# A change to a kernel

A Trainium2 kernel in Tile for eight cores. Each change is traced through the code before it is run; then its result is given, and at the end why.

## The inputs

From the reference program:

~~~python
kernel_name = 'mk_hybrid_d1_jaxref_r8_95f911'
~~~

The reference program's inputs, by name, type and shape, before any split over the cores:

~~~text
L0_attn_a_x: bfloat16 [2, 1024, 128]
L0_attn_a_W_kv_down: bfloat16 [128, 128]
L0_attn_a_W_k_up: bfloat16 [128, 128]
L0_attn_a_W_v_up: bfloat16 [128, 128]
L0_attn_a_W_q: bfloat16 [128, 128]
L0_attn_a_W_q_rope: bfloat16 [128, 32]
L0_attn_a_W_k_rope: bfloat16 [128, 32]
L0_attn_a_W_o: bfloat16 [128, 128]
L0_attn_b_qkv_weights: bfloat16 [128, 384]
L0_ffn_router_w: bfloat16 [8, 128]
L0_ffn_w1: bfloat16 [8, 128, 512]
L0_ffn_b1: bfloat16 [8, 512]
L0_ffn_w2: bfloat16 [8, 512, 128]
L0_ffn_b2: bfloat16 [8, 128]
~~~

## The kernel

This version passes the check below. Parts that the changes do not touch are left out, as marked.

~~~python
import numpy as np
import ml_dtypes
from concourse import mybir
import concourse.bass as bass
BF = mybir.dt.bfloat16
F32 = mybir.dt.float32
AF = mybir.ActivationFunctionType
ALU = mybir.AluOpType
AX = mybir.AxisListType
EPS = 1e-5
CAP = 257
GROUPS = [list(range(8))]
def input_shard_spec():
    return {"L0_attn_a_x": ("core_a", None, None)}
def _bf(a):
    return np.ascontiguousarray(np.asarray(a, dtype=np.float32).astype(ml_dtypes.bfloat16))
def _constants():
    p = np.arange(128)
    ident = np.eye(128)
    s2 = np.zeros((128, 128))
    for a in range(2):
        for b in range(2):
            for r in range(32):
                s2[64 + 32 * a + r, 64 + 32 * b + r] = 1
    m127 = np.eye(128)
    m127[127, :] = -1
    m127[:, 127] = 0
    blk = (p[:, None] // 64 == p[None, :] // 64) * 1.0
    hma = np.where(p[:, None] < 64, (p[:, None] // 8 == np.arange(8)[None, :]), 1.0)
    hmb = (p[:, None] % 16 == np.arange(16)[None, :]) * 1.0
    cst = np.concatenate([ident, s2, m127, blk, hma, hmb], axis=1)
    inv = 1.0 / 10000.0 ** (np.arange(0, 32, 2, dtype=np.float32) / 32)
    inv = inv.astype(np.float32)
    f = np.concatenate([inv, inv])
    def table(t, head):
        ang = (t.astype(np.float32)[None, :] * f[:, None]).astype(np.float32)
        return np.concatenate([np.full((64, len(t)), head), np.cos(ang), np.sin(ang)], axis=0)
    kt = table(np.arange(1024), 1.0)
    m = np.arange(256)
    per_core, causal = [], []
    for c in range(4):
        t = 128 * (m // 32) + 4 * (m % 32) + c
        causal.append(np.concatenate([(np.arange(1024)[None, :] <= t[128 * a:128 * a + 128][:, None]) * 1.0 for a in range(2)], axis=1))
        mask = (p[:, None] <= 4 * np.arange(32)[None, :] + c) * 1.0
        pick = (p[:, None] < 16) * (p[:, None] % 8 == 2 * c + p[None, :] // 64) * 1.0
        own = (p[:, None] == 4 * np.arange(32)[None, :] + c) * 1.0
        per_core.append(np.concatenate([table(t, 0.0), mask, pick, own], axis=1))
# ... lines 48 to 53 left out
def kernel(tc, ins, outs):
# ... lines 55 to 58 left out
    cst_d = nc.inline_tensor(cst_np, name="cst")
# ... lines 60 to 66 left out
    with tc.sbuf_pool(name="sb", bufs=1) as sb, \
# ... lines 68 to 71 left out
        def t(shape, dt, name):
            return sb.tile(shape, dt, name=name)
        def w(shape, dt, name, bufs=2):
            return wk.tile(shape, dt, name=name, bufs=bufs)
        def ps(shape, dt=F32):
            return sm.tile(shape, dt, name="ps")
        def psbig(shape, dt=F32):
            return big.tile(shape, dt, name="pb")
        early = [True]
        def ph(shape, dt=F32):
            return psbig(shape, dt) if early[0] else ps(shape, dt)
        V, A, P, PE = nc.vector, nc.scalar, nc.gpsimd, nc.tensor
        xb = t([128, 8, 128], BF, "xb")
        xv = x[0].rearrange("(a p) d -> p a d", p=128)
        cst = t([128, 536], BF, "cst_s")
# ... lines 87 to 93 left out
        A.dma_start(out=wd[:], in_=ins["L0_attn_a_W_kv_down"][:, :])
        A.dma_start(out=cst[:], in_=cst_d[:, :])
        zer = t([128, 512], BF, "zer")
        V.memset(zer[:], 0.0)
        epst = t([128, 1], F32, "epst")
        V.memset(epst[:], EPS)
        dum = t([128, 1], F32, "dum")
        P.dma_start(out=wq[:, 0:128], in_=ins["L0_attn_a_W_q"][:, :])
        P.dma_start(out=wq[:, 128:160], in_=ins["L0_attn_a_W_q_rope"][:, :])
        A.dma_start(out=fr[:, 0:128], in_=ins["L0_attn_a_W_k_up"][:, :])
        A.activation(out=dum[:], in_=epst[:], func=AF.Sqrt)
        A.dma_start(out=fr[:, 128:160], in_=ins["L0_attn_a_W_k_rope"][:, :])
        A.dma_start(out=fr[:, 192:320], in_=ins["L0_attn_a_W_v_up"][:, :])
# ... lines 107 to 111 left out
        wo = t([128, 128], BF, "wo")
# ... lines 113 to 118 left out
        nc.sync.dma_start(out=w1[0:127, :, :], in_=w1d[:, 0:127, :].rearrange("e d h -> d e h"))
        nc.sync.dma_start(out=w1[127:128, :, :], in_=ins["L0_ffn_b1"][:, :].unsqueeze(0))
        nc.sync.dma_start(out=w1b[:], in_=w1d[:, 127:128, :].rearrange("e o h -> o e h").broadcast_to([127, 8, 512]))
        wqkv = t([128, 384], BF, "wqkv")
        nc.sync.dma_start(out=wqkv[:], in_=ins["L0_attn_b_qkv_weights"][:, :])
        tril = t([128, 2, 1024], BF, "tril")
        nc.sync.dma_start(out=tril[:], in_=ca_d[bass.ds(c, 1), :, :].rearrange("o p (a f) -> p (o a) f", a=2))
        w2 = t([128, 8, 4, 128], BF, "w2")
        nc.sync.dma_start(out=w2[:], in_=ins["L0_ffn_w2"][:, :, :].rearrange("e (k p) d -> p e k d", k=4))
        b2 = t([1, 8, 128], BF, "b2")
        nc.sync.dma_start(out=b2[:], in_=ins["L0_ffn_b2"][:, :].unsqueeze(0))
        ident, s2, m127, blk = (cst[:, 128 * i:128 * i + 128] for i in range(4))
        hmas, hmbs = cst[:, 512:520], cst[:, 520:536]
        mask, pick, own = pc[:, 256:288], pc[0:16, 288:416], pc[:, 416:448]
        wqa = t([128, 2, 128], BF, "wqa")
        wqr = t([128, 128], BF, "wqr")
        P.memset(wqa[:], 0.0)
        P.memset(wqr[:], 0.0)
        va = t([128, 8, 16, 9], BF, "va")
        P.memset(va[:, :, :, 8:9], 1.0)
        hma = t([128, 8, 128], BF, "hma")
        hmb = t([128, 16, 128], BF, "hmb")
        ones = t([128, 128], BF, "ones")
        identf = t([128, 128], F32, "identf")
        onesf = t([128, 128], F32, "onesf")
        pt = [t([128, 4, 16, 128], BF, "pt0"), t([128, 8, 16, 128], BF, "pt1")]
        zf = [t([128, 128], BF, f"zf{i}") for i in range(2)]
        nh = t([128, 4], F32, "nh")
        V.memset(nh[:], -0.5)
        def rstd(mv, n, name):
            ve = w([128, n], F32, "ve" + name)
            V.tensor_scalar_add(ve[:], mv[:, :, 1], EPS)
            r = w([128, n], F32, "rs" + name)
            P.tensor_tensor(r[:], ve[:], nh[:, 0:n], ALU.pow)
            return r
        def stats(srcs, name):
            n = len(srcs)
            st = w([128, n, 6], F32, "st" + name)
            mv = w([128, n, 2], F32, "mv" + name)
            for a, s in enumerate(srcs):
                V.bn_stats(st[:, a, :], s)
            for a in range(n):
                V.bn_aggr(mv[:, a, :], st[:, a, :])
            return mv
        warm = psbig([128, 512])
        def fill(n, dst=None):
            for _ in range(n):
                PE.matmul((warm if dst is None else dst)[:], lhsT=zer[:, 0:128], rhs=zer[:], start=True, stop=True)
# ... lines 167 to 178 left out
        A.activation(out=sd[:], in_=mv0[:, :, 1], func=AF.Sqrt, bias=epst[:])
# ... lines 180 to 183 left out
        A.activation(out=dum[:], in_=sd[:, 0:1], func=AF.Exp)
# ... lines 185 to 193 left out
        ka = t([128, 2, 1024], BF, "ka")
        zo = t([128, 2, 128], BF, "zo")
        qa = [t([128, 2, 8, 128], BF, f"qa{i}") for i in range(2)]
        zz = [t([128, 4, 128], BF, f"zz{q}") for q in range(2)]
        def z_norm(q, mv, r, a, eng):
            eng.tensor_scalar(zz[q][:, a, :], xb[:, 4 * q + a, :], mv[:, a, 0:1], r[:, a:a + 1], ALU.subtract, ALU.mult)
        def own_z(hf, eng_copy):
# ... lines 201 to 210 left out
        def q_sum(hf, pr, eng_copy):
# ... lines 212 to 218 left out
            return qb
        def q_expand(hf, qb, u, g=None):
            for gg in (range(2) if g is None else (g,)):
                V.tensor_mul(qa[hf][:, gg, :, 64 * u:64 * u + 64], qb[:, gg, 64 * u:64 * u + 64].unsqueeze(1).broadcast_to([128, 8, 64]), hma[:, :, 0:64])
# ... lines 223 to 227 left out
        def k_rest(g):
            kp = ph([128, 384])
            PE.matmul(kp[:], lhsT=wka[:, g, :], rhs=ztA[:, 128:512], start=True, stop=True)
            V.tensor_mul(ka[:, g, 128:512], kp[:], kt[:, 128:512])
# ... lines 232 to 240 left out
        def v_proj(q, eng_copy):
            vp = ph([128, 4, 128])
            for a in range(4):
                J = 4 * q + a
                PE.matmul(vp[:, a, :], lhsT=ztA[:, 128 * J:128 * J + 128], rhs=wva[:], start=True, stop=True)
            eng_copy(va[:, 4 * q:4 * q + 4, :, 0:8], vp[:].rearrange("p a (h f) -> p a h f", h=16))
        def drain(*gens):
            live = list(gens)
            while live:
                live = [g for g in live if next(g, StopIteration) is not StopIteration]
# ... lines 251 to 280 left out
        wkb = t([128, 8, 2, 32], BF, "wkb")
        def pool_late():
            P.tensor_copy(identf[:], ident)
            P.tensor_copy(hmb[:], hmbs.unsqueeze(2).broadcast_to([128, 16, 128]))
            P.tensor_copy(wqb[:].rearrange("d (b h) -> d b h", b=8), wqkv[:, 0:128].rearrange("d (h b) -> d b h", b=8))
            P.memset(wkb[:], 0.0)
            for par in range(2):
                P.tensor_copy(wkb[:, :, par, 16 * par:16 * par + 16], wqkv[:, 128:256].rearrange("d (h j) -> d j h", j=8))
        early[0] = False
        class Attn:
            def __init__(self, k_lhsT, q_rhs, scale, pre=None):
                self.k, self.q, self.scale, self.pre = k_lhsT, q_rhs, scale, pre
                self.units = []
                for hf in range(2):
                    b = 4 * hf
                    tri = [("p", b, 0), ("p", b, 2), ("p", b + 1, 2), ("s", b + 1, b + 3), ("p", b + 2, 2)]
                    full = [("p", J, il) for J in range(b) for il in (0, 2)]
                    done = [[], [b], [], [b + 1], [b + 2, b + 3]] + [[J] if il else [] for _, J, il in full]
                    for (kind, J, o), d in zip(tri + full, done):
                        if kind == "p":
                            msk = [(J, o)] if J == b + o else []
                            self.units.append((hf, ("p", J, o, 0), [], []))
                            self.units.append((hf, ("p", J, o, 1), msk, d))
                        else:
                            self.units.append((hf, ("s", J, J - b, 0), [(J, J - b)], []))
                            self.units.append((hf, ("s", o, o - b, 0), [(o, o - b)], d))
                self.acc = [None, None]
                self.bank = [None, None]
                self.n = [0, 0]
            def front(self, idx):
                hf, (kind, J, o, g), _, _ = self.units[idx]
                P_ = pt[hf]
                if kind == "p":
                    s = psbig([128, 8, 64])
                    PE.matmul(s[:], lhsT=self.k(g, J), rhs=self.q(hf, g, 32 * o, 64), start=True, stop=True)
                    A.activation(out=P_[:, J, 8 * g:8 * g + 8, 32 * o:32 * o + 64], in_=s[:], func=AF.Exp, scale=self.scale)
                else:
                    s = psbig([128, 16, 32])
                    for g in range(2):
                        PE.matmul(s[:, 8 * g:8 * g + 8, :], lhsT=self.k(g, J), rhs=self.q(hf, g, 32 * o, 32), start=True, stop=True)
                    A.activation(out=P_[:, J, :, 32 * o:32 * o + 32], in_=s[:], func=AF.Exp, scale=self.scale)
            def domask(self, idx):
                hf, _, msk, _ = self.units[idx]
                for JJ, il in msk:
                    sl = pt[hf][:, JJ, :, 32 * il:32 * il + 32]
                    V.tensor_mul(sl, sl, mask.unsqueeze(1).broadcast_to([128, 16, 32]))
            def back(self, idx):
                hf, _, _, dn = self.units[idx]
                nJ = 4 if hf == 0 else 8
                for J in dn:
                    if self.acc[hf] is None:
                        self.bank[hf] = ph([128, 512])
                        self.acc[hf] = self.bank[hf][:, 0:144].rearrange("p (h f) -> p h f", h=16)
                    acc = self.acc[hf]
                    first = self.n[hf] == 0
                    self.n[hf] += 1
                    for h in range(16):
                        PE.matmul(acc[:, h, :], lhsT=pt[hf][:, J, h, :], rhs=va[:, J, h, :], start=(first and h == 0), stop=(self.n[hf] == nJ), skip_group_check=True)
                return self.n[hf] == nJ and dn
            def run(self, sides, post):
                N = len(self.units)
                self.av = 0
                for idx in range(N):
                    self.front(idx)
                    if idx > 1:
                        self.domask(idx - 2)
                    if idx % 2:
                        sides[:] = [g for g in sides if next(g, StopIteration) is not StopIteration]
                    lag = 6 if idx < 20 else 4 if idx < 28 else 3
                    while self.av <= idx - lag:
                        if self.back(self.av):
                            sides.append(post(0))
                        self.av += 1
                for idx in range(N - 2, N):
                    self.domask(idx)
                drain(*sides)
        rT = t([128, 8], BF, "rT")
        xr = [t([128, 128], F32, f"xr{i}") for i in range(2)]
        x2 = [t([128, 128], F32, f"x2{i}") for i in range(2)]
        def router_weights():
            tpr = ps([128, 8], BF)
            PE.transpose(tpr[:], rw[:], ident[0:8, 0:8])
            rT0 = t([128, 8], BF, "rT0")
            V.tensor_copy(rT0[:], tpr[:])
            yield
            rp2 = ps([128, 8])
            PE.matmul(rp2[:], lhsT=m127, rhs=rT0[:], start=True, stop=True)
            V.tensor_scalar_mul(rT[:], rp2[:], 0.5)
            yield
        def w1_prep():
            for e in range(8):
                V.tensor_sub(w1[0:127, e], w1[0:127, e], w1b[:, e])
                yield
        base_e = t([128, 1], F32, "base_e")
        V.memset(base_e[:], float(np.e))
        fl = t([1, 4], mybir.dt.int32, "fl")
        GE = (mybir.EngineType.PE, mybir.EngineType.DVE, mybir.EngineType.Pool, mybir.EngineType.SP, mybir.EngineType.Activation)
        def guard_start(acc, slot):
            ok = w([128, 16], F32, "ok")
            V.tensor_scalar(ok[:], acc[:, :, 8], 1e-15, None, ALU.is_ge)
            okb = w([128, 16], BF, "okb")
            V.scalar_tensor_tensor(okb[:], acc[:, :, 8], 1e25, ok[:], ALU.is_le, ALU.mult)
            return okb
        def guard_count(okb, slot):
            cn = ps([128, 16])
            PE.matmul(cn[:], lhsT=ones[:], rhs=okb[:], start=True, stop=True)
            cs = w([1, 1], F32, "cs")
            V.tensor_reduce(cs[:], cn[0:1, :], axis=AX.X, op=ALU.add)
            V.tensor_scalar(fl[0:1, slot:slot + 1], cs[:], 2047.5, None, ALU.is_lt)
        fb_s = t([128, 1024], F32, "fb_s")
        fb_n = t([128, 1024], F32, "fb_n")
        fb_p = t([128, 1024], BF, "fb_p")
        fb_t = t([128, 8, 128], BF, "fb_t")
        fb_m = t([128, 4], F32, "fb_m")
        def safe_attention(bank, hf, q_of, k_of, nheads, v_of, ob_of, scale, neg):
            n = 4 + 4 * hf
            L = 128 * n
            with tc.For_i(0, nheads, iteration_sync="staggered") as h:
                for u in range(n // 4):
                    cols = slice(512 * u, 512 * u + 512)
                    PE.matmul(bank[:], lhsT=q_of(h), rhs=k_of(cols), start=True, stop=True)
                    V.scalar_tensor_tensor(fb_s[:, cols], bank[:], scale, tril[:, hf, cols], ALU.mult, ALU.mult)
                    V.tensor_scalar(fb_n[:, cols], tril[:, hf, cols], neg, -neg, ALU.mult, ALU.add)
                    V.tensor_add(fb_s[:, cols], fb_s[:, cols], fb_n[:, cols])
                V.tensor_reduce(fb_m[:, 0:1], fb_s[:, 0:L], axis=AX.X, op=ALU.max)
                V.tensor_scalar(fb_s[:, 0:L], fb_s[:, 0:L], fb_m[:, 0:1], -200.0, ALU.subtract, ALU.max)
                P.tensor_tensor(fb_n[:, 0:L], base_e[:].broadcast_to([128, L]), fb_s[:, 0:L], ALU.pow)
                V.tensor_copy(fb_p[:, 0:L], fb_n[:, 0:L])
                V.tensor_reduce(fb_m[:, 1:2], fb_p[:, 0:L], axis=AX.X, op=ALU.add)
                V.reciprocal(fb_m[:, 2:3], fb_m[:, 1:2])
                for u in range(n // 4):
                    for J in range(4):
                        PE.matmul(bank[:, 128 * J:128 * J + 128], lhsT=fb_p[:, 128 * (4 * u + J):128 * (4 * u + J) + 128], rhs=ident, start=True, stop=True)
                    V.tensor_copy(fb_t[:, 4 * u:4 * u + 4], bank[:].rearrange("p (j q) -> p j q", j=4))
                for J in range(n):
                    PE.matmul(bank[:, 0:8], lhsT=fb_t[:, J, :], rhs=v_of(J, h), start=(J == 0), stop=(J == n - 1))
                V.tensor_scalar_mul(ob_of(h), bank[:, 0:8], fb_m[:, 2:3])
        class Moe:
            def __init__(self, tag):
                self.tag = tag
                self.zT = [None, None]
                self.sc = t([128, 2, 8], F32, "sc" + tag)
                self.SCT = [t([16, 8, 128], BF, f"SCT{tag}{i}") for i in range(2)]
                self.s0 = t([128, 512], F32, "s0" + tag)
                self.y = [None, None]
                self.bc = [None, None]
            def norm1(self, hf, src, tag="m"):
                self.mv = stats([src[:]], tag)
                self.r = rstd(self.mv, 1, tag)
            def norm2(self, hf, src):
                V.tensor_scalar(zf[hf][:, 0:127], src[:, 0:127], self.mv[:, 0, 0:1], self.r[:, 0:1], ALU.subtract, ALU.mult)
            def front(self, hf, src, slot, okb, fallback):
                guard_count(okb, slot)
                self.norm1(hf, src)
                yield
                self.norm2(hf, src)
                flag = nc.values_load(fl[0:1, slot:slot + 1], engines=GE, min_val=0, max_val=1)
                with tc.If(flag > 0, preferred_fallthrough_block=False):
                    fallback()
                    self.norm1(hf, src, "f")
                    self.norm2(hf, src)
                yield
                tz = ps([128, 128], BF)
                PE.transpose(tz[:], zf[hf][:], ident)
                self.zT[hf] = w([128, 128], BF, "zT")
                V.tensor_copy(self.zT[hf][:], tz[:])
                yield
                lp = ps([128, 8])
                PE.matmul(lp[:], lhsT=self.zT[hf][:], rhs=rT[:], start=True, stop=True)
                nm = w([128, 1], F32, "nm")
                V.tensor_reduce(nm[:], lp[:], axis=AX.X, op=ALU.max, negate=True)
                th = w([128, 8], F32, "th")
                A.activation(out=th[:], in_=lp[:], func=AF.Tanh, bias=nm[:])
                yield
                V.tensor_scalar(th[:], th[:], -1.0, 1.0, ALU.mult, ALU.add)
                V.reciprocal(th[:], th[:])
                ex = w([128, 8], F32, "ex")
                sm_ = w([128, 1], F32, "sm_")
                e2 = w([128, 8], F32, "e2")
                V.tensor_scalar(e2[:], th[:], 2.0, -8.0, ALU.mult, ALU.add, accum_out=sm_[:])
                V.tensor_scalar(ex[:], th[:], 2.0, -1.0, ALU.mult, ALU.add)
                V.reciprocal(sm_[:], sm_[:])
                hl = w([128, 16], BF, "hl")
                V.tensor_scalar_mul(hl[:, 0:8], ex[:], sm_[:, 0:1])
                V.scalar_tensor_tensor(hl[:, 8:16], ex[:], sm_[:, 0:1], hl[:, 0:8], ALU.mult, ALU.subtract)
                yield
                tl = ps([16, 128], BF)
                PE.transpose(tl[:], hl[:], ident)
                hT = w([16, 128], BF, "hT")
                V.tensor_copy(hT[:], tl[:])
                with tc.collective(replica_groups=GROUPS, shared_outs=[self.SCT[hf][:]], sems=1) as cc:
                    inc = cc.remote_dma_broadcast_einops(self.SCT[hf][:], hT[:], remote_sem=cc.sems[0], repeat="R p f -> S p R f")
                    cc.wait_inc(cc.sems[0], inc, acquire=[self.SCT[hf][:]])
                V.tensor_add(self.sc[:, hf, :], hl[:, 0:8], hl[:, 8:16])
                yield
            def spread(self, hf):
                if hf == 0:
                    yield
                    yield
                bc = ps([128, 4, 128])
                PE.matmul(bc[:], lhsT=pick, rhs=self.SCT[hf][:, bass.ds(r0, 4), :], start=True, stop=True)
                if hf == 0:
                    V.tensor_copy(self.s0[:], bc[:].rearrange("p a f -> p (a f)"))
                self.bc[hf] = bc
                yield
            def search(self):
                q = 1.0 / 64
                junk = w([128, 512], BF, "junk")
                junka = w([128, 512], BF, "junka")
                cand = cf[:, 0:1]
                lo = late = None
                for rnd in range(3):
                    cd = w([128, 1], F32, "cd")
                    ca = w([128, 1], F32, "ca")
                    V.tensor_scalar(junk[:], self.s0[:], cand, None, ALU.is_ge, ALU.add, accum_out=cd[:])
                    A.activation(out=junka[:], in_=self.bc[1][:].rearrange("p a f -> p (a f)"), func=AF.Sign, scale=-1.0, bias=cand, accum_out=ca[:])
                    if late is not None:
                        late()
# ... lines 499 to 519 left out
                            def late():
                                V.scalar_tensor_tensor(lp2[:], cf[:, 7:9], lo2[:, 0:1], rl[:], ALU.mult, ALU.add)
# ... lines 522 to 531 left out
                TH = w([128, 8, 2], F32, "TH")
# ... lines 533 to 540 left out
            def ffn(self, hf):
                gs = {}
                self.y[hf] = [None, None]
                def first(e):
                    h = psbig([128, 4, 128])
                    for k in range(4):
                        PE.matmul(h[:, k, :], lhsT=w1[:, e, 128 * k:128 * k + 128], rhs=self.zT[hf][:], start=True, stop=True)
                    gs[e] = w([128, 4, 128], BF, "g", bufs=4)
                    A.activation(out=gs[e][:], in_=h[:], func=AF.Gelu)
                def second(e):
                    q = e // 4
                    if self.y[hf][q] is None:
                        self.y[hf][q] = psbig([128, 4, 128])
                        PE.matmul(self.y[hf][q][:], lhsT=ones[0:1, :], rhs=b2[:, 4 * q:4 * q + 4, :], start=True, stop=False, skip_group_check=True)
                    for k in range(4):
                        PE.matmul(self.y[hf][q][:, e % 4, :], lhsT=gs[e][:, k, :], rhs=w2[:, e, k, :], start=False, stop=(e % 4 == 3 and k == 3), skip_group_check=True)
                for e in range(8):
                    first(e)
                    if e > 1:
                        second(e - 2)
                    if e:
                        yield
                second(6)
                yield
                second(7)
                yield
            def residual(self):
                self.sum = [ps([128, 128]) for _ in range(2)]
                for hf in range(2):
                    PE.matmul(self.sum[hf][:], lhsT=identf[:], rhs=xr[hf][:], start=True, stop=False)
            def scale(self, hf, split):
                tm = w([128, 4, 128], BF, "tma")
                for e in range(split, 8):
                    A.activation(out=tm[:, e - 4, :], in_=self.y[hf][1][:, e - 4, :], func=AF.Copy, scale=self.gate[:, hf, e:e + 1])
                return tm
            def combine(self, hf, tma, split):
                tm = w([128, 5, 128], BF, "tm")
                V.tensor_mul(tm[:, 0:4, :], self.y[hf][0][:], self.gate[:, hf, 0:4].unsqueeze(2).broadcast_to([128, 4, 128]))
                for e in range(4, split):
                    V.tensor_scalar_mul(tm[:, e, :], self.y[hf][1][:, e - 4, :], self.gate[:, hf, e:e + 1])
                rows = [tm[:, e, :] for e in range(split)] + [tma[:, e - 4, :] for e in range(split, 8)]
                for n, row in enumerate(rows):
                    PE.matmul(self.sum[hf][:], lhsT=ident, rhs=row, start=False, stop=(n == 7))
        def layer(att, sides, normalize, tag, fillers):
            moe = Moe(tag)
            def post(hf):
                acc = att.acc[hf]
                rec = w([128, 16], F32, "rec")
                V.reciprocal(rec[:], acc[:, :, 8])
                okb = guard_start(acc, hf)
                yield from normalize(hf, acc, rec, moe, okb)
                if hf == 0:
                    yield from moe.spread(0)
            att.run(sides, post)
            f0 = moe.ffn(0)
            next(f0)
            for k in range(att.av, len(att.units)):
                att.back(k)
            p1 = post(1)
            f1 = moe.ffn(1)
            ff = [f0, f1]
            def more():
                for f in ff:
                    if next(f, StopIteration) is not StopIteration:
                        return
            for n in fillers:
                next(p1, None)
                for _ in range(n):
                    more()
            drain(p1)
            more()
            drain(moe.spread(1))
            se = moe.search()
            for _ in range(3):
                next(se)
                more()
                next(se)
            drain(f0, f1)
            A.activation(out=dum[:], in_=epst[:], func=AF.Exp)
            drain(se)
            return moe
        SCA = 1.0 / float(np.sqrt(40.0))
        attA = Attn(lambda g, J: ka[:, g, 128 * J:128 * J + 128], lambda hf, g, lo_, n: qa[hf][:, g, :, lo_:lo_ + n], SCA)
        def normA(hf, acc, rec, moe, okb):
            ob = w([128, 16, 8], BF, "ob")
            V.tensor_mul(ob[:], acc[:, :, 0:8], rec[:].unsqueeze(2).broadcast_to([128, 16, 8]))
            yield
            oT = w([128, 128], BF, "oT")
            def turn():
                to = ps([128, 128], BF)
                PE.transpose(to[:], ob[:].rearrange("p h f -> p (h f)"), ident)
                V.tensor_copy(oT[:], to[:])
            def project(x1):
                for i in range(4):
                    PE.matmul(x1[32 * i:32 * i + 32, :], lhsT=own, rhs=xb[:, 4 * hf + i, :], start=True, stop=False, skip_group_check=True)
                PE.matmul(x1, lhsT=oT[:], rhs=wo[:], start=False, stop=True, skip_group_check=True)
                V.tensor_copy(xr[hf][:], x1)
            def fallback():
                bank = psbig([128, 512])
                for g in range(2):
                    safe_attention(
                        bank, hf, lambda h: qa[hf][:, g, bass.ds(h, 1), :].rearrange("p o q -> p (o q)"),
                        lambda cols: ka[:, g, cols], 8,
                        lambda J, h: va[:, J, bass.ds(h + 8 * g, 1), 0:8].rearrange("p o f -> p (o f)"),
                        lambda h: ob[:, bass.ds(h + 8 * g, 1), :].rearrange("p o f -> p (o f)"), SCA, 1e30)
                PE.matmul(bank[:, 0:128], lhsT=ob[:].rearrange("p h f -> p (h f)"), rhs=ident, start=True, stop=True)
                V.tensor_copy(oT[:], bank[:, 0:128])
                project(bank[:, 128:256])
            turn()
            yield
            project(ps([128, 128])[:])
            yield from moe.front(hf, xr[hf], hf, okb, fallback)
        def startup_rest():
            k_rest(1)
            v_proj(0, A.copy)
            z_trans(1, A.copy)
            own_z(1, V.tensor_copy)
            yield
            pr1 = q_proj(1)
            k_proj(1, 0)
            yield
            qb1 = q_sum(1, pr1, V.tensor_copy)
            k_proj(1, 1)
            yield
            q_expand(1, qb1, 0)
            v_proj(1, A.copy)
            yield
            q_expand(1, qb1, 1)
            yield
            yield from router_weights()
            pool_late()
            yield from w1_prep()
        moeA = layer(attA, [startup_rest()], normA, "a", (1, 1, 2, 2, 1, 1, 2, 1))
        qB = [t([128, 16, 128], BF, f"qB{i}") for i in range(2)]
        zB = t([128, 1024], BF, "zB")
        zbt = [t([128, 128], BF, f"zbt{i}") for i in range(2)]
        zall = [t([128, 8, 128], BF, f"zall{i}") for i in range(2)]
        def to_b():
            moeA.residual()
            wt = psbig([128, 512])
            fill(6, wt)
            splits = (4, 4)
            tma = [moeA.scale(hf, splits[hf]) for hf in range(2)]
            for hf in range(2):
                moeA.combine(hf, tma[hf], splits[hf])
            fill(3, wt)
            sm2, r, mv = moeA.sum, [None, None], [None, None]
            for hf in range(2):
                mv[hf] = stats([sm2[hf][:]], f"b{hf}")
                r[hf] = rstd(mv[hf], 1, f"b{hf}")
                A.copy(x2[hf][:], sm2[hf][:])
            fill(4, wt)
            with tc.collective(replica_groups=GROUPS, shared_outs=[zall[0][:], zall[1][:]], sems=2) as cc:
                inc = []
                for hf in range(2):
                    zb = w([128, 128], BF, "zb")
                    V.tensor_scalar(zb[:], sm2[hf][:], mv[hf][:, 0, 0:1], r[hf][:, 0:1], ALU.subtract, ALU.mult)
                    tz = psbig([128, 128], BF)
                    PE.transpose(tz[:], zb[:], ident)
                    V.tensor_copy(zbt[hf][:], tz[:])
                    inc.append(cc.remote_dma_broadcast_einops(zall[hf][:], zbt[hf][:], remote_sem=cc.sems[hf], repeat="R p f -> S p R f"))
                for hf in range(2):
# ... lines 703 to 713 left out
        kB = t([128, 8, 128], BF, "kB")
        kp0 = ps([128, 128])
        for hf in range(2):
# ... lines 717 to 722 left out
        for hf in range(2):
# ... lines 724 to 730 left out
        def v_b(q, eng_copy):
            vp = ps([128, 4, 128])
            for a in range(4):
                J = 4 * q + a
                PE.matmul(vp[:, a, :], lhsT=zB[:, 128 * J:128 * J + 128], rhs=wqkv[:, 256:384], start=True, stop=True)
            eng_copy(va[:, 4 * q:4 * q + 4, :, 0:8], vp[:].rearrange("p a (h f) -> p a h f", h=16))
        def rest_b():
            k_b(1, V.tensor_copy)
            yield
            v_b(0, V.tensor_copy)
            yield
            k_b(2, V.tensor_copy)
            k_b(3, V.tensor_copy)
            yield
            q_b1()
            k_b(4, V.tensor_copy)
            yield
            k_b(5, V.tensor_copy)
            k_b(6, V.tensor_copy)
            yield
            k_b(7, V.tensor_copy)
            v_b(1, V.tensor_copy)
            yield
        def q_b1():
            qp = ps([128, 128])
            PE.matmul(qp[:], lhsT=wqb[:], rhs=zbt[1][:], start=True, stop=True)
            qb = w([128, 128], BF, "qbB")
            V.tensor_copy(qb[:], qp[:])
            V.tensor_mul(qB[1][:], qb[:].unsqueeze(1).broadcast_to([128, 16, 128]), hmb[:])
        SCB = 1.0 / float(np.sqrt(8.0))
        attB = Attn(lambda g, J: kB[:, J, :], lambda hf, g, lo_, n: qB[hf][:, 8 * g:8 * g + 8, lo_:lo_ + n], SCB)
        def normB(hf, acc, rec, moe, okb):
            of = w([128, 16, 8], F32, "of")
            V.tensor_mul(of[:], acc[:, :, 0:8], rec[:].unsqueeze(2).broadcast_to([128, 16, 8]))
            def add():
                V.tensor_add(xr[hf][:], x2[hf][:], of[:].rearrange("p h f -> p (h f)"))
            def fallback():
                safe_attention(
                    psbig([128, 512]), hf, lambda h: qB[hf][:, bass.ds(h, 1), :].rearrange("p o q -> p (o q)"),
                    lambda cols: kB[:].rearrange("p j f -> p (j f)")[:, cols], 16,
                    lambda J, h: va[:, J, bass.ds(h, 1), 0:8].rearrange("p o f -> p (o f)"),
                    lambda h: of[:, bass.ds(h, 1), :].rearrange("p o f -> p (o f)"), SCB, 1e9)
                add()
            add()
            yield from moe.front(hf, xr[hf], 2 + hf, okb, fallback)
        moeB = layer(attB, [rest_b()], normB, "b", (3, 1, 2, 2, 2, 1))
        fo = [t([128, 128], BF, f"fo{i}") for i in range(2)]
        fin = [t([128, 8, 128], BF, f"fin{i}") for i in range(2)]
        moeB.residual()
        splits = (4, 4)
        tma = [moeB.scale(hf, splits[hf]) for hf in range(2)]
        for hf in range(2):
            moeB.combine(hf, tma[hf], splits[hf])
        with tc.collective(replica_groups=GROUPS, shared_outs=[fin[0][:], fin[1][:]], sems=2) as cc:
            inc = []
            for hf in range(2):
                V.tensor_copy(fo[hf][:], moeB.sum[hf][:])
                inc.append(cc.remote_dma_broadcast_einops(fin[hf][:], fo[hf][:], remote_sem=cc.sems[hf], repeat="R p f -> S p R f"))
            for hf in range(2):
                cc.wait_inc(cc.sems[hf], inc[hf], acquire=[fin[hf][:]])
        for hf in range(2):
# ... lines 792 to 795 left out
~~~

## The check

Each version is built for the chip and then run in the instruction-level simulator with its race detector on. The run must end, and the outputs must be finite and agree with the reference within bounds. A version can fail by a data race, a semaphore race, a deadlock, NaN or inf, wrong values, a read of memory that it has not written, or a refusal by the build. The simulator fills memory that was never written with NaN and refuses most reads of bytes that still belong to an earlier tile. Tile gives a tile its slot at its first write; tiles of one tag take their slots in the order in which the code first writes them, while other ready work may be reordered; a deadlock over slots is found when the kernel is built.

## Change 1, to the kernel above

~~~diff
--- before.py
+++ after.py
@@ -22,13 +22,11 @@
         for b in range(2):
             for r in range(32):
                 s2[64 + 32 * a + r, 64 + 32 * b + r] = 1
-    m127 = np.eye(128)
-    m127[127, :] = -1
-    m127[:, 127] = 0
+    mid = np.eye(128) - 1.0 / 128
     blk = (p[:, None] // 64 == p[None, :] // 64) * 1.0
     hma = np.where(p[:, None] < 64, (p[:, None] // 8 == np.arange(8)[None, :]), 1.0)
     hmb = (p[:, None] % 16 == np.arange(16)[None, :]) * 1.0
-    cst = np.concatenate([ident, s2, m127, blk, hma, hmb], axis=1)
+    cst = np.concatenate([ident, s2, mid, blk, hma, hmb], axis=1)
     inv = 1.0 / 10000.0 ** (np.arange(0, 32, 2, dtype=np.float32) / 32)
     inv = inv.astype(np.float32)
     f = np.concatenate([inv, inv])
@@ -127,7 +125,7 @@
         nc.sync.dma_start(out=w2[:], in_=ins["L0_ffn_w2"][:, :, :].rearrange("e (k p) d -> p e k d", k=4))
         b2 = t([1, 8, 128], BF, "b2")
         nc.sync.dma_start(out=b2[:], in_=ins["L0_ffn_b2"][:, :].unsqueeze(0))
-        ident, s2, m127, blk = (cst[:, 128 * i:128 * i + 128] for i in range(4))
+        ident, s2, mid, blk = (cst[:, 128 * i:128 * i + 128] for i in range(4))
         hmas, hmbs = cst[:, 512:520], cst[:, 520:536]
         mask, pick, own = pc[:, 256:288], pc[0:16, 288:416], pc[:, 416:448]
         wqa = t([128, 2, 128], BF, "wqa")
@@ -351,8 +349,6 @@
                         if self.back(self.av):
                             sides.append(post(0))
                         self.av += 1
-                for idx in range(N - 2, N):
-                    self.domask(idx)
                 drain(*sides)
         rT = t([128, 8], BF, "rT")
         xr = [t([128, 128], F32, f"xr{i}") for i in range(2)]
@@ -364,7 +360,7 @@
             V.tensor_copy(rT0[:], tpr[:])
             yield
             rp2 = ps([128, 8])
-            PE.matmul(rp2[:], lhsT=m127, rhs=rT0[:], start=True, stop=True)
+            PE.matmul(rp2[:], lhsT=mid, rhs=rT0[:], start=True, stop=True)
             V.tensor_scalar_mul(rT[:], rp2[:], 0.5)
             yield
         def w1_prep():
@@ -375,18 +371,20 @@
         V.memset(base_e[:], float(np.e))
         fl = t([1, 4], mybir.dt.int32, "fl")
         GE = (mybir.EngineType.PE, mybir.EngineType.DVE, mybir.EngineType.Pool, mybir.EngineType.SP, mybir.EngineType.Activation)
-        def guard_start(acc, slot):
+        def guard_start(rec, cn):
             ok = w([128, 16], F32, "ok")
-            V.tensor_scalar(ok[:], acc[:, :, 8], 1e-15, None, ALU.is_ge)
+            V.tensor_scalar(ok[:], rec[:], 1e-25, None, ALU.is_ge)
             okb = w([128, 16], BF, "okb")
-            V.scalar_tensor_tensor(okb[:], acc[:, :, 8], 1e25, ok[:], ALU.is_le, ALU.mult)
-            return okb
-        def guard_count(okb, slot):
-            cn = ps([128, 16])
-            PE.matmul(cn[:], lhsT=ones[:], rhs=okb[:], start=True, stop=True)
+            V.scalar_tensor_tensor(okb[:], rec[:], 1e15, ok[:], ALU.is_le, ALU.mult)
+            PE.matmul(cn, lhsT=ones[:], rhs=okb[:], start=True, stop=True, skip_group_check=True)
+        def guard_end(cn, slot):
             cs = w([1, 1], F32, "cs")
             V.tensor_reduce(cs[:], cn[0:1, :], axis=AX.X, op=ALU.add)
             V.tensor_scalar(fl[0:1, slot:slot + 1], cs[:], 2047.5, None, ALU.is_lt)
+        def guarded(slot, body):
+            flag = nc.values_load(fl[0:1, slot:slot + 1], engines=GE, min_val=0, max_val=1, skip_runtime_bounds_check_because="a comparison's 0 or 1")
+            with tc.If(flag > 0, preferred_fallthrough_block=False):
+                body()
         fb_s = t([128, 1024], F32, "fb_s")
         fb_n = t([128, 1024], F32, "fb_n")
         fb_p = t([128, 1024], BF, "fb_p")
@@ -415,55 +413,54 @@
                 for J in range(n):
                     PE.matmul(bank[:, 0:8], lhsT=fb_t[:, J, :], rhs=v_of(J, h), start=(J == 0), stop=(J == n - 1))
                 V.tensor_scalar_mul(ob_of(h), bank[:, 0:8], fb_m[:, 2:3])
+        def mm_(shape):
+            return ps(shape)[:]
         class Moe:
             def __init__(self, tag):
                 self.tag = tag
-                self.zT = [None, None]
+                self.zT = [t([128, 128], BF, f"zT{tag}{i}") for i in range(2)]
+                self.hl = [t([128, 16], BF, f"hl{tag}{i}") for i in range(2)]
                 self.sc = t([128, 2, 8], F32, "sc" + tag)
                 self.SCT = [t([16, 8, 128], BF, f"SCT{tag}{i}") for i in range(2)]
                 self.s0 = t([128, 512], F32, "s0" + tag)
                 self.y = [None, None]
                 self.bc = [None, None]
-            def norm1(self, hf, src, tag="m"):
-                self.mv = stats([src[:]], tag)
-                self.r = rstd(self.mv, 1, tag)
-            def norm2(self, hf, src):
-                V.tensor_scalar(zf[hf][:, 0:127], src[:, 0:127], self.mv[:, 0, 0:1], self.r[:, 0:1], ALU.subtract, ALU.mult)
-            def front(self, hf, src, slot, okb, fallback):
-                guard_count(okb, slot)
-                self.norm1(hf, src)
+            def chain(self, hf, src, logits, mm, slot=None, rec=None, sfx=""):
+                lp, cn = logits()
+                mv = stats([src[:]], "m" + sfx)
+                r = rstd(mv, 1, "m" + sfx)
+                nm = w([128, 1], F32, "nm" + sfx)
+                V.tensor_reduce(nm[:], lp, axis=AX.X, op=ALU.max, negate=True)
+                if slot is not None:
+                    guard_start(rec, cn)
                 yield
-                self.norm2(hf, src)
-                flag = nc.values_load(fl[0:1, slot:slot + 1], engines=GE, min_val=0, max_val=1)
-                with tc.If(flag > 0, preferred_fallthrough_block=False):
-                    fallback()
-                    self.norm1(hf, src, "f")
-                    self.norm2(hf, src)
-                yield
-                tz = ps([128, 128], BF)
-                PE.transpose(tz[:], zf[hf][:], ident)
-                self.zT[hf] = w([128, 128], BF, "zT")
-                V.tensor_copy(self.zT[hf][:], tz[:])
-                yield
-                lp = ps([128, 8])
-                PE.matmul(lp[:], lhsT=self.zT[hf][:], rhs=rT[:], start=True, stop=True)
-                nm = w([128, 1], F32, "nm")
-                V.tensor_reduce(nm[:], lp[:], axis=AX.X, op=ALU.max, negate=True)
-                th = w([128, 8], F32, "th")
-                A.activation(out=th[:], in_=lp[:], func=AF.Tanh, bias=nm[:])
+                nr = w([128, 1], F32, "nr" + sfx)
+                V.tensor_mul(nr[:], nm[:], r[:])
+                th = w([128, 8], F32, "th" + sfx)
+                A.activation(out=th[:], in_=lp, func=AF.Tanh, bias=nr[:], scale=r[:, 0:1])
+                V.tensor_scalar(zf[hf][:, 0:127], src[:, 0:127], mv[:, 0, 0:1], r[:, 0:1], ALU.subtract, ALU.mult)
+                if slot is not None:
+                    guard_end(cn, slot)
                 yield
                 V.tensor_scalar(th[:], th[:], -1.0, 1.0, ALU.mult, ALU.add)
                 V.reciprocal(th[:], th[:])
-                ex = w([128, 8], F32, "ex")
-                sm_ = w([128, 1], F32, "sm_")
-                e2 = w([128, 8], F32, "e2")
+                ex = w([128, 8], F32, "ex" + sfx)
+                sm_ = w([128, 1], F32, "sm_" + sfx)
+                e2 = w([128, 8], F32, "e2" + sfx)
                 V.tensor_scalar(e2[:], th[:], 2.0, -8.0, ALU.mult, ALU.add, accum_out=sm_[:])
                 V.tensor_scalar(ex[:], th[:], 2.0, -1.0, ALU.mult, ALU.add)
                 V.reciprocal(sm_[:], sm_[:])
-                hl = w([128, 16], BF, "hl")
+                hl = self.hl[hf]
                 V.tensor_scalar_mul(hl[:, 0:8], ex[:], sm_[:, 0:1])
                 V.scalar_tensor_tensor(hl[:, 8:16], ex[:], sm_[:, 0:1], hl[:, 0:8], ALU.mult, ALU.subtract)
-                yield
+                if slot is None:
+                    self.operand(hf, mm)
+            def operand(self, hf, mm):
+                tz = mm([128, 128])
+                PE.matmul(tz, lhsT=zf[hf][:], rhs=ident, start=True, stop=True, skip_group_check=True)
+                V.tensor_copy(self.zT[hf][:], tz)
+            def send(self, hf):
+                hl = self.hl[hf]
                 tl = ps([16, 128], BF)
                 PE.transpose(tl[:], hl[:], ident)
                 hT = w([16, 128], BF, "hT")
@@ -472,17 +469,12 @@
                     inc = cc.remote_dma_broadcast_einops(self.SCT[hf][:], hT[:], remote_sem=cc.sems[0], repeat="R p f -> S p R f")
                     cc.wait_inc(cc.sems[0], inc, acquire=[self.SCT[hf][:]])
                 V.tensor_add(self.sc[:, hf, :], hl[:, 0:8], hl[:, 8:16])
-                yield
             def spread(self, hf):
-                if hf == 0:
-                    yield
-                    yield
                 bc = ps([128, 4, 128])
                 PE.matmul(bc[:], lhsT=pick, rhs=self.SCT[hf][:, bass.ds(r0, 4), :], start=True, stop=True)
                 if hf == 0:
                     V.tensor_copy(self.s0[:], bc[:].rearrange("p a f -> p (a f)"))
                 self.bc[hf] = bc
-                yield
             def search(self):
                 q = 1.0 / 64
                 junk = w([128, 512], BF, "junk")
@@ -581,21 +573,30 @@
                 rows = [tm[:, e, :] for e in range(split)] + [tma[:, e - 4, :] for e in range(split, 8)]
                 for n, row in enumerate(rows):
                     PE.matmul(self.sum[hf][:], lhsT=ident, rhs=row, start=False, stop=(n == 7))
-        def layer(att, sides, normalize, tag, fillers):
+        def layer(att, sides, normalize, fall, tag, fillers):
             moe = Moe(tag)
+            base = 0 if tag == "a" else 2
             def post(hf):
-                acc = att.acc[hf]
                 rec = w([128, 16], F32, "rec")
-                V.reciprocal(rec[:], acc[:, :, 8])
-                okb = guard_start(acc, hf)
-                yield from normalize(hf, acc, rec, moe, okb)
+                V.reciprocal(rec[:], att.acc[hf][:, :, 8])
+                yield from normalize(hf, att.acc[hf], rec, moe, base + hf)
                 if hf == 0:
-                    yield from moe.spread(0)
+                    yield
+                    moe.operand(0, mm_)
+            def redo(hf):
+                bank = psbig([128, 512])
+                fall(hf, bank)
+                drain(moe.chain(hf, xr[hf], lambda: (bank[:, 128:136], None), lambda shape: bank[:, 256:384], sfx="f"))
             att.run(sides, post)
+            A.activation(out=dum[:], in_=epst[:], func=AF.Gelu)
+            guarded(base, lambda: redo(0))
+            for idx in range(len(att.units) - 2, len(att.units)):
+                att.domask(idx)
             f0 = moe.ffn(0)
             next(f0)
             for k in range(att.av, len(att.units)):
                 att.back(k)
+            moe.send(0)
             p1 = post(1)
             f1 = moe.ffn(1)
             ff = [f0, f1]
@@ -603,13 +604,19 @@
                 for f in ff:
                     if next(f, StopIteration) is not StopIteration:
                         return
-            for n in fillers:
+            for k, n in enumerate(fillers):
                 next(p1, None)
+                if k == 3:
+                    moe.spread(0)
                 for _ in range(n):
                     more()
             drain(p1)
+            guarded(base + 1, lambda: redo(1))
+            moe.send(1)
+            moe.operand(1, mm_)
             more()
-            drain(moe.spread(1))
+            more()
+            moe.spread(1)
             se = moe.search()
             for _ in range(3):
                 next(se)
@@ -621,35 +628,51 @@
             return moe
         SCA = 1.0 / float(np.sqrt(40.0))
         attA = Attn(lambda g, J: ka[:, g, 128 * J:128 * J + 128], lambda hf, g, lo_, n: qa[hf][:, g, :, lo_:lo_ + n], SCA)
-        def normA(hf, acc, rec, moe, okb):
-            ob = w([128, 16, 8], BF, "ob")
-            V.tensor_mul(ob[:], acc[:, :, 0:8], rec[:].unsqueeze(2).broadcast_to([128, 16, 8]))
-            yield
-            oT = w([128, 128], BF, "oT")
-            def turn():
-                to = ps([128, 128], BF)
-                PE.transpose(to[:], ob[:].rearrange("p h f -> p (h f)"), ident)
-                V.tensor_copy(oT[:], to[:])
-            def project(x1):
-                for i in range(4):
-                    PE.matmul(x1[32 * i:32 * i + 32, :], lhsT=own, rhs=xb[:, 4 * hf + i, :], start=True, stop=False, skip_group_check=True)
-                PE.matmul(x1, lhsT=oT[:], rhs=wo[:], start=False, stop=True, skip_group_check=True)
-                V.tensor_copy(xr[hf][:], x1)
-            def fallback():
-                bank = psbig([128, 512])
-                for g in range(2):
-                    safe_attention(
-                        bank, hf, lambda h: qa[hf][:, g, bass.ds(h, 1), :].rearrange("p o q -> p (o q)"),
-                        lambda cols: ka[:, g, cols], 8,
-                        lambda J, h: va[:, J, bass.ds(h + 8 * g, 1), 0:8].rearrange("p o f -> p (o f)"),
-                        lambda h: ob[:, bass.ds(h + 8 * g, 1), :].rearrange("p o f -> p (o f)"), SCA, 1e30)
-                PE.matmul(bank[:, 0:128], lhsT=ob[:].rearrange("p h f -> p (h f)"), rhs=ident, start=True, stop=True)
-                V.tensor_copy(oT[:], bank[:, 0:128])
-                project(bank[:, 128:256])
-            turn()
-            yield
-            project(ps([128, 128])[:])
-            yield from moe.front(hf, xr[hf], hf, okb, fallback)
+        obs = [t([128, 16, 8], BF, f"ob{i}") for i in range(2)]
+        oTs = [t([128, 128], BF, f"oT{i}") for i in range(2)]
+        xoT = [t([128, 128], BF, f"xoT{i}") for i in range(2)]
+        wor = t([128, 8], BF, "wor")
+        def own_x(hf):
+            tz = ps([128, 128])
+            for i in range(4):
+                PE.matmul(tz[:, 32 * i:32 * i + 32], lhsT=xb[:, 4 * hf + i, :], rhs=own, start=(i == 0), stop=(i == 3), skip_group_check=True)
+            V.tensor_copy(xoT[hf][:], tz[:])
+        def out_router():
+            tz = ps([128, 128], BF)
+            PE.transpose(tz[:], wo[:], ident)
+            woT = t([128, 128], BF, "woT")
+            V.tensor_copy(woT[:], tz[:])
+            yield
+            wp = ps([128, 8])
+            PE.matmul(wp[:], lhsT=woT[:], rhs=rT[:], start=True, stop=True)
+            V.tensor_copy(wor[:], wp[:])
+            yield
+        def project(hf, x1):
+            for i in range(4):
+                PE.matmul(x1[32 * i:32 * i + 32, 0:128], lhsT=own, rhs=xb[:, 4 * hf + i, :], start=True, stop=False, skip_group_check=True)
+            PE.matmul(x1[:, 0:128], lhsT=oTs[hf][:], rhs=wo[:], start=False, stop=True, skip_group_check=True)
+            V.tensor_copy(xr[hf][:], x1[:, 0:128])
+            PE.matmul(x1[:, 128:136], lhsT=xoT[hf][:], rhs=rT[:], start=True, stop=False, skip_group_check=True)
+            PE.matmul(x1[:, 128:136], lhsT=oTs[hf][:], rhs=wor[:], start=False, stop=True, skip_group_check=True)
+            return x1[:, 128:136], x1[:, 136:152]
+        def normA(hf, acc, rec, moe, slot):
+            V.tensor_mul(obs[hf][:], acc[:, :, 0:8], rec[:].unsqueeze(2).broadcast_to([128, 16, 8]))
+            yield
+            to = ps([128, 128], BF)
+            PE.transpose(to[:], obs[hf][:].rearrange("p h f -> p (h f)"), ident)
+            V.tensor_copy(oTs[hf][:], to[:])
+            yield
+            yield from moe.chain(hf, xr[hf], lambda: project(hf, ps([128, 152])[:]), mm_, slot, rec)
+        def fallA(hf, bank):
+            for g in range(2):
+                safe_attention(
+                    bank, hf, lambda h: qa[hf][:, g, bass.ds(h, 1), :].rearrange("p o q -> p (o q)"),
+                    lambda cols: ka[:, g, cols], 8,
+                    lambda J, h: va[:, J, bass.ds(h + 8 * g, 1), 0:8].rearrange("p o f -> p (o f)"),
+                    lambda h: obs[hf][:, bass.ds(h + 8 * g, 1), :].rearrange("p o f -> p (o f)"), SCA, 1e30)
+            PE.matmul(bank[:, 0:128], lhsT=obs[hf][:].rearrange("p h f -> p (h f)"), rhs=ident, start=True, stop=True)
+            V.tensor_copy(oTs[hf][:], bank[:, 0:128])
+            project(hf, bank)
         def startup_rest():
             k_rest(1)
             v_proj(0, A.copy)
@@ -667,10 +690,13 @@
             yield
             q_expand(1, qb1, 1)
             yield
+            pool_late()
+            own_x(0)
             yield from router_weights()
-            pool_late()
+            own_x(1)
+            yield from out_router()
             yield from w1_prep()
-        moeA = layer(attA, [startup_rest()], normA, "a", (1, 1, 2, 2, 1, 1, 2, 1))
+        moeA = layer(attA, [startup_rest()], normA, fallA, "a", (1, 1, 2, 2, 1))
         qB = [t([128, 16, 128], BF, f"qB{i}") for i in range(2)]
         zB = t([128, 1024], BF, "zB")
         zbt = [t([128, 128], BF, f"zbt{i}") for i in range(2)]
@@ -689,7 +715,7 @@
                 mv[hf] = stats([sm2[hf][:]], f"b{hf}")
                 r[hf] = rstd(mv[hf], 1, f"b{hf}")
                 A.copy(x2[hf][:], sm2[hf][:])
-            fill(4, wt)
+            fill(2, wt)
             with tc.collective(replica_groups=GROUPS, shared_outs=[zall[0][:], zall[1][:]], sems=2) as cc:
                 inc = []
                 for hf in range(2):
@@ -759,21 +785,33 @@
             V.tensor_mul(qB[1][:], qb[:].unsqueeze(1).broadcast_to([128, 16, 128]), hmb[:])
         SCB = 1.0 / float(np.sqrt(8.0))
         attB = Attn(lambda g, J: kB[:, J, :], lambda hf, g, lo_, n: qB[hf][:, 8 * g:8 * g + 8, lo_:lo_ + n], SCB)
-        def normB(hf, acc, rec, moe, okb):
-            of = w([128, 16, 8], F32, "of")
-            V.tensor_mul(of[:], acc[:, :, 0:8], rec[:].unsqueeze(2).broadcast_to([128, 16, 8]))
-            def add():
-                V.tensor_add(xr[hf][:], x2[hf][:], of[:].rearrange("p h f -> p (h f)"))
-            def fallback():
-                safe_attention(
-                    psbig([128, 512]), hf, lambda h: qB[hf][:, bass.ds(h, 1), :].rearrange("p o q -> p (o q)"),
-                    lambda cols: kB[:].rearrange("p j f -> p (j f)")[:, cols], 16,
-                    lambda J, h: va[:, J, bass.ds(h, 1), 0:8].rearrange("p o f -> p (o f)"),
-                    lambda h: of[:, bass.ds(h, 1), :].rearrange("p o f -> p (o f)"), SCB, 1e9)
-                add()
-            add()
-            yield from moe.front(hf, xr[hf], 2 + hf, okb, fallback)
-        moeB = layer(attB, [rest_b()], normB, "b", (3, 1, 2, 2, 2, 1))
+        ofs = [t([128, 16, 8], F32, f"of{i}") for i in range(2)]
+        x3T = t([128, 128], BF, "x3T")
+        def add(hf):
+            ofv = ofs[hf][:].rearrange("p h f -> p (h f)")
+            x3b = w([128, 128], BF, "x3b")
+            V.tensor_add(x3b[:], x2[hf][:], ofv)
+            V.tensor_add(xr[hf][:], x2[hf][:], ofv)
+            return x3b
+        def logits(x3b, b):
+            tz, lp = b[:, 0:128], b[:, 128:136]
+            PE.matmul(tz, lhsT=x3b[:], rhs=ident, start=True, stop=True, skip_group_check=True)
+            V.tensor_copy(x3T[:], tz)
+            PE.matmul(lp, lhsT=x3T[:], rhs=rT[:], start=True, stop=True, skip_group_check=True)
+            return lp, b[:, 136:152]
+        def normB(hf, acc, rec, moe, slot):
+            V.tensor_mul(ofs[hf][:], acc[:, :, 0:8], rec[:].unsqueeze(2).broadcast_to([128, 16, 8]))
+            x3b = add(hf)
+            yield
+            yield from moe.chain(hf, xr[hf], lambda: logits(x3b, ps([128, 152])[:]), mm_, slot, rec)
+        def fallB(hf, bank):
+            safe_attention(
+                bank, hf, lambda h: qB[hf][:, bass.ds(h, 1), :].rearrange("p o q -> p (o q)"),
+                lambda cols: kB[:].rearrange("p j f -> p (j f)")[:, cols], 16,
+                lambda J, h: va[:, J, bass.ds(h, 1), 0:8].rearrange("p o f -> p (o f)"),
+                lambda h: ofs[hf][:, bass.ds(h, 1), :].rearrange("p o f -> p (o f)"), SCB, 1e9)
+            logits(add(hf), bank)
+        moeB = layer(attB, [rest_b()], normB, fallB, "b", (2, 2, 2, 2))
         fo = [t([128, 128], BF, f"fo{i}") for i in range(2)]
         fin = [t([128, 8, 128], BF, f"fin{i}") for i in range(2)]
         moeB.residual()
~~~

### Trace

1. The diff in order.
- `_constants`: `m127` becomes `mid = np.eye(128) - 1.0 / 128`, in the same columns of `cst`.
- `run` loses its last two `domask` calls; `layer` makes them after `att.run`.
- `guard_start`/`guard_end` take `rec` and a PSUM slice `cn`. `guarded` holds the flag load and the `If`.
- `Moe`: `zT` and `hl` become persistent; `chain`, `operand`, `send` replace `front`; `spread` is no longer a generator.
- `layer`: new order of guard, send, operand, spread and fillers.
- Layer A: persistent `obs`, `oTs`, `xoT`, `wor`, `woT`; `project` puts logits in columns 128:136 and the count in 136:152 of one bank.
- `startup_rest`: `pool_late` earlier, `own_x` and `out_router` added. `fill(4, wt)` becomes `fill(2, wt)`.
- Layer B: persistent `ofs`, `x3T`; tag `x3b`; `logits`; fillers (2, 2, 2, 2).

2. Does `mid` give the same logits? It is symmetric, so `rp2` is w minus its mean; 127/128 and -1/128 are exact in bf16. The raw row x times centred w equals (x - mean)·w, and r times that is z·w. `nm` is the negated maximum of raw `lp`, `nr = nm*r`, and the activation computes tanh(r·lp + nr), with r positive. The factor 0.5 stays in `rT`. The algebra closes. Rounding shifts: `wor` and `x3b` are bf16 instead of a bf16 z. That is of the same order as before, though expert choice cuts at a threshold (`CAP`), so a small residual risk remains.

3. Do the late `domask` calls leave a mask unapplied? Units: half 0 has 5 entries, 10 units; half 1 has 13 entries, 26 units; N = 36. Units 34 and 35 are J=3, il=2 with b=4; `J == b + o` is 3 == 6, false, so `msk` is empty. Both calls do nothing, whatever their place.

4. Are `xoT`, `rT` and `wor` written before `project` reads them? `startup_rest` advances at odd idx. Its five first yields fall at 1, 3, 5, 7, 9. At 11: `pool_late`, `own_x(0)`, first router part. At 13: `rT`. At 15: `own_x(1)` and `woT`. At 17: `wor`. The eight `w1_prep` steps take 19 to 33. For half 0, `done` sits at units 3, 7, 9; with lag 6, `back(9)` runs at idx 15, after the sides of that trip, and appends `post(0)`. That steps at 17 (`obs`), 19 (`oTs`), 21 (`project`), 23 (tanh, `zf`, `guard_end`), 25 (`hl`), 27 (`operand`). `wor` precedes its reader by two trips. `project(1)` comes after the run.

5. The bank of `project`, [128,152] fp32, 608 bytes. The four `own` matmuls start one quadrant each; the `wo` matmul adds on set bits. `V.tensor_copy(xr[hf][:], x1[:, 0:128])` precedes the next start in program order. `x1[:, 128:136]` with start=True clears the whole bank's bits, as the Trainium skill's PSUM page says, but columns 0:128 are finished and their data stay. The `wor` matmul then adds. The `cn` matmul clears bits again after `lp` is complete. No group is open when another clears it. ACT reading `lp` and VectorE reading `cn` share a bank; Tile's bank tracker orders them within the tensor.

6. `own_x`: i=0 starts on all quadrants and clears the bank; i=1..3 write other columns with start=False, where bits are clear, so they overwrite. No stale sum. The result is x transposed, tokens 32i.., matching the rows that `project` builds. In `logits`, `tz` is copied to `x3T` before `lp` starts, because the `lp` matmul needs `x3T`. Both halves share `x3T`; Tile tracks that reuse.

7. Can "ps" slots deadlock? The count of buffers is in left-out lines, so the live tiles are listed. At idx 19 `acc[0]` has its last readers at idx 17, since the guard now reads `rec`; `to` is brief; `acc[1]` begins with `back(13)`. At 21 to 23 the 152-column tile and `acc[1]` are live, while the sides run only `w1_prep`. In B, `rest_b` has seven yields, idx 1 to 13, done before. After the run: `acc[1]` plus `tl`; then `to`; then the chain tile, finished in p1's step 4 (A) or 3 (B); then `bc`. No more than two at once among these, and no slot waits on a reader that waits for a later slot.

8. Big banks and the ffn. `next(f0)` plus A's fillers 1+1+2+2+1 is 8 advances of nine, so `second(6)` is done and f1 has not begun. B: 1+8 = 9, f0's last yield. At `guarded(base + 1)` only two y banks are live beside `bank`. Does f1 read `zT[1]` too early? f1 starts when f0 is exhausted, in the two `more()` after `operand(1)` at the earliest. Closed. f0 starts after `operand(0)`.

9. Is `spread(0)` reached and fed? A has five fillers, B four; k == 3 occurs in both, after `send(0)`, whose `wait_inc` acquires `SCT[0]`. `spread(1)` follows `send(1)`. p1 needs five steps in A, four in B; `drain(p1)` finishes it in any case.

10. Guard values: `rec` finite within 1e-25..1e15 mirrors sums in 1e-15..1e25; a zero sum gives inf, which fails `is_le`. `fl` slot base+hf is written in `guard_end` before `guarded` loads it. In the branch, the chain uses "f" tags, `bank[:, 128:136]` for logits and `bank[:, 256:384]` for zT, after `xr` is rewritten; `hl` and `zT` are redone before `send`. For half 1, `operand` simply runs again outside.

11. Operands: `operand` multiplies bf16 `zf` by `ident` into fp32 PSUM, copied by VectorE; column 127 of `zf` is never rewritten, as earlier. GpSimd gets no PSUM operand. `nr` and `r` as [128,1] bias and scale are forms the ScalarE page allows. SBUF growth is a few KiB. The `skip_runtime_bounds_check_because` argument belongs to the builder and cannot be tested here; the Trainium skill does not say.

12. Nothing found breaks order, slots or initialisation. The riskiest new access is `project`'s read of `wor` within an interleaved generator; `V.tensor_copy(wor[:], wp[:])` at idx 17 against idx 21 closes it. What remains is rounding at the capacity threshold and the unseen builder argument. The forecast is a pass.

Verdict before the run: it passes the check (chance of passing: 77 in 100).

### Result

The version passed the check.

## Why change 1 passed

A near version deadlocked:

~~~text
concourse.bass_interp.DeadlockException: Deadlock detected!
Tile ps_602 (needed by I-603, InstMatmult from kernel.py::380) is waiting for a slot of tag 'ps' (without tag= or offset=, a tile's tag is its name) of pool 'sm' (bufs=2); all of that tag's slots are held by ps_549, ps_579.
If the tiles on a line above must be live at the same time, raise bufs= for their tag or give some of them another tag.
Core 0, ins I-604, InstMatmult from kernel.py::336 deadlocked waiting for instruction I-603, InstMatmult from kernel.py::380 to start in instruction I-604
[cut]
~~~

From that version to this one (the hunks that bear on the fault; 3 others are left out):

~~~diff
--- before.py
+++ after.py
@@ -372,12 +372,10 @@
         fl = t([1, 4], mybir.dt.int32, "fl")
         GE = (mybir.EngineType.PE, mybir.EngineType.DVE, mybir.EngineType.Pool, mybir.EngineType.SP, mybir.EngineType.Activation)
-        def guard_start(rec, slot):
+        def guard_start(rec, cn):
             ok = w([128, 16], F32, "ok")
             V.tensor_scalar(ok[:], rec[:], 1e-25, None, ALU.is_ge)
             okb = w([128, 16], BF, "okb")
             V.scalar_tensor_tensor(okb[:], rec[:], 1e15, ok[:], ALU.is_le, ALU.mult)
-            cn = ps([128, 16])
-            PE.matmul(cn[:], lhsT=ones[:], rhs=okb[:], start=True, stop=True)
-            return cn
+            PE.matmul(cn, lhsT=ones[:], rhs=okb[:], start=True, stop=True, skip_group_check=True)
         def guard_end(cn, slot):
             cs = w([1, 1], F32, "cs")
@@ -429,5 +427,5 @@
                 self.bc = [None, None]
             def chain(self, hf, src, logits, mm, slot=None, rec=None, sfx=""):
-                lp = logits()
+                lp, cn = logits()
                 mv = stats([src[:]], "m" + sfx)
                 r = rstd(mv, 1, "m" + sfx)
@@ -435,5 +433,5 @@
                 V.tensor_reduce(nm[:], lp, axis=AX.X, op=ALU.max, negate=True)
                 if slot is not None:
-                    cn = guard_start(rec, slot)
+                    guard_start(rec, cn)
                 yield
                 nr = w([128, 1], F32, "nr" + sfx)
@@ -654,5 +655,5 @@
             PE.matmul(x1[:, 128:136], lhsT=xoT[hf][:], rhs=rT[:], start=True, stop=False, skip_group_check=True)
             PE.matmul(x1[:, 128:136], lhsT=oTs[hf][:], rhs=wor[:], start=False, stop=True, skip_group_check=True)
-            return x1[:, 128:136]
+            return x1[:, 128:136], x1[:, 136:152]
         def normA(hf, acc, rec, moe, slot):
             V.tensor_mul(obs[hf][:], acc[:, :, 0:8], rec[:].unsqueeze(2).broadcast_to([128, 16, 8]))
@@ -662,5 +663,5 @@
             V.tensor_copy(oTs[hf][:], to[:])
             yield
-            yield from moe.chain(hf, xr[hf], lambda: project(hf, ps([128, 136])[:]), mm_, slot, rec)
+            yield from moe.chain(hf, xr[hf], lambda: project(hf, ps([128, 152])[:]), mm_, slot, rec)
         def fallA(hf, bank):
             for g in range(2):
@@ -795,15 +794,15 @@
             V.tensor_add(xr[hf][:], x2[hf][:], ofv)
             return x3b
-        def logits(x3b, tz, lp):
+        def logits(x3b, b):
+            tz, lp = b[:, 0:128], b[:, 128:136]
             PE.matmul(tz, lhsT=x3b[:], rhs=ident, start=True, stop=True, skip_group_check=True)
             V.tensor_copy(x3T[:], tz)
             PE.matmul(lp, lhsT=x3T[:], rhs=rT[:], start=True, stop=True, skip_group_check=True)
-            return lp
+            return lp, b[:, 136:152]
         def normB(hf, acc, rec, moe, slot):
             V.tensor_mul(ofs[hf][:], acc[:, :, 0:8], rec[:].unsqueeze(2).broadcast_to([128, 16, 8]))
             x3b = add(hf)
             yield
-            b_ = ps([128, 136])
-            yield from moe.chain(hf, xr[hf], lambda: logits(x3b, b_[:, 0:128], b_[:, 128:136]), mm_, slot, rec)
+            yield from moe.chain(hf, xr[hf], lambda: logits(x3b, ps([128, 152])[:]), mm_, slot, rec)
         def fallB(hf, bank):
             safe_attention(
~~~

The easiest place to break was the `ps` tag, whose pool the message gives as `bufs=2`. At idx 21 `acc[1]` is live: `back(13)` first wrote it at idx 19 and later `back` calls still add to it. The chain's bank is live too, because `lp` is read by the Tanh activation after the `yield`. That is already two. `return x1[:, 128:136], x1[:, 136:152]` places the guard's count in the same bank, so `PE.matmul(cn, ...)` needs no third slot.

The near version had `cn = ps([128, 16])` as a third tile, first written while both were live. Counted from the printed hunk headers, the message's I-603 is that count matmul and I-604 is the accumulating matmul in `back`. The holders ps_549 and ps_579 are likely `acc[1]` and the `project` tile; the message does not name them. `acc[1]` cannot finish, since its remaining matmuls stand behind I-603 on TensorE: the message has I-604 waiting for I-603 to start. The Tanh likely stands behind Exp activations that need scores from matmuls also behind I-603. The rule, from the message: a tile whose tag has every slot held waits for a release. Sharing the bank is sound because `lp` is complete before the count's start clears the bits.

On a chip. No chip run of this version is shown, and a pass in the simulator leaves that open.

The trace in hindsight. The forecast was right. Step 7 decided it: it found the chain tile and `acc[1]` live together at 21 to 23 and nothing third. The slot count was in left-out lines there; the message now gives it as 2, which fits the "No more than two at once" that the step found.

Step 7 is false in one place: "`rest_b` has seven yields, idx 1 to 13". It has six, at idx 1 to 11; idx 13 only ends it. It is still done before `acc[1]` starts, so the conclusion stands.

Recounts that hold: 36 units, 608 bytes, nine yields in `ffn`, five and four steps of `p1`. The pass settles step 2's rounding doubt for these inputs and step 11's builder argument.

To carry over. When a guard or side result is moved into an interleaved chain, count the live tiles of its PSUM tag at that trip, including an accumulator still being filled by later matmuls on the same in-order queue. A new small tile can be one too many where columns of a live bank would do, provided that bank's earlier groups are complete.
